# A change to a kernel

A Trainium2 kernel in Tile. Each change is traced through the code before it is run; then its result is given, and at the end why.

## The inputs

From the reference program:

~~~python
kernel_name = 'mk_gnn_preln_d2_gnn_r8_118a41'
~~~

The reference program's inputs, by name, type and shape:

~~~text
x: float32 [12500, 128]
src: int32 [200000]
dst: int32 [200000]
edge_attr_50: float32 [200000, 50]
L0_gnn_W_rel: float32 [128, 128]
L0_gnn_W_root: float32 [128, 128]
L0_gnn_b_rel: float32 [128]
L1_gnn_We1: float32 [50, 128]
L1_gnn_be1: float32 [128]
L1_gnn_We2: float32 [128, 128]
L1_gnn_be2: float32 [128]
L1_gnn_Wn1: float32 [128, 128]
L1_gnn_bn1: float32 [128]
L1_gnn_Wn2: float32 [128, 128]
L1_gnn_bn2: float32 [128]
~~~

## The kernel

This version passes the check below.

~~~python
import math
from contextlib import ExitStack
import concourse.bass as bass
import concourse.tile as tile
from concourse import mybir
from concourse.bass import ds
from concourse.masks import make_identity
from concourse._compat import with_exitstack
F32 = mybir.dt.float32
I32 = mybir.dt.int32
AF = mybir.ActivationFunctionType
ALU = mybir.AluOpType
AX = mybir.AxisListType
PSUM = bass.MemoryType.PSUM
DRAM = bass.MemoryType.DRAM
P = 128
D = 128
GT = 8
GE = GT * P
W = 128
WG = 512
GL = 4
NB = 4
HB = 6
OB = 3
EG = 2
XB = 4
FB = 4
EP = 51
EPS = 1e-5
def batches_of(n_nodes):
    batches = []
    n0 = 0
    while n0 < n_nodes:
        nt = min(NB, (n_nodes - n0) // P)
        rows = P if nt else n_nodes - n0
        nt = max(nt, 1)
        batches.append((n0, rows, nt))
        n0 += rows * nt
    return batches
def last_groups(n_nodes, n_edges):
    ng = -(-n_edges // GE)
    groups = []
    for end in range(NB * P, n_nodes + NB * P, NB * P):
        share = min(end / n_nodes, 1.0)
        edges = share * n_edges + 5 * math.sqrt(n_edges * share * (1 - share)) + 16
        groups.append(min(ng - 1, -(-math.ceil(edges) // GE) - 1))
    return groups
def starts_needed(n_nodes, n_edges):
    ng = -(-n_edges // GE)
    need = [0] * ng
    for b, e in enumerate(last_groups(n_nodes, n_edges)):
        for g in range(e + 1, ng):
            need[g] = min((b + 1) * NB * P, n_nodes)
    return need
@with_exitstack
def kernel_body(
    ctx: ExitStack,
    tc: tile.TileContext,
    n_edges: int,
    x: bass.AP,
    src_t: bass.AP,
    dst_t: bass.AP,
    ef_t: bass.AP,
    need: bass.AP,
    w_rel_t: bass.AP,
    w_root_t: bass.AP,
    b_rel: bass.AP,
    we1: bass.AP,
    be1: bass.AP,
    we2: bass.AP,
    be2: bass.AP,
    wn1: bass.AP,
    bn1: bass.AP,
    wn2: bass.AP,
    bn2: bass.AP,
    out: bass.AP,
):
    nc = tc.nc
    N = x.shape[0]
    EF = we1.shape[0]
    assert EF <= EP == ef_t.shape[0]
    NT = src_t.shape[1]
    NG = NT // GT
    NW = -(-N // WG)
    assert NG <= 512 and N + W <= NW * WG
    ready = last_groups(N, n_edges)
    NBT = len(ready)
    batches = [(b * NB * P, min(NB, -(-(N - b * NB * P) // P))) for b in range(NBT)]
    FG = min(NG, NBT + FB)
    def rows_of(ap, n0, rows, nt):
        return ap[n0 : n0 + rows * nt, :].rearrange("(t p) d -> p t d", p=rows)
    def all_rows(t, rows, nt):
        return t.unsqueeze(1).to_broadcast([P, NB, D])[:rows, :nt, :]
    const = ctx.enter_context(tc.tile_pool(name="const", bufs=1))
    dram = ctx.enter_context(tc.tile_pool(name="dram", bufs=1, space=DRAM))
    def single(shape, name, dtype=F32):
        return const.tile(shape, dtype, name=name)
    h0_d = dram.tile([N, D], F32, name="h0_d")
    h1_d = dram.tile([N, D], F32, name="h1_d")
    agg = single([P, NW * WG], "agg")
    keep = single([P, -(-N // P), D], "keep")
    src_sb = single([P, NT], "src_sb", I32)
    rel = single([P, NG, GT], "rel")
    base_i = single([1, NG], "base_i", I32)
    bad_i = single([1, 1], "bad_i", I32)
    w_root_sb, w_rel_sb = single([D, D], "w_root_sb"), single([D, D], "w_rel_sb")
    we1_sb, we2_sb = single([EF, D], "we1_sb"), single([D, D], "we2_sb")
    wn1_sb, wn2_sb = single([D, D], "wn1_sb"), single([D, D], "wn2_sb")
    be1_sb, bn1_sb = single([D, 1], "be1_sb"), single([D, 1], "bn1_sb")
    be2_sb = single([P, D], "be2_sb")
    b_rel_r, bn2_r = single([1, NB, D], "b_rel_r"), single([1, NB, D], "bn2_r")
    ident, iota = single([P, P], "ident"), single([P, WG], "iota")
    eps, ones_c, ones_r = single([P, 1], "eps"), single([P, 1], "ones_c"), single([1, P], "ones_r")
    zero = single([P, 1], "zero")
    with (
        tc.tile_pool(name="fast", bufs=1) as fp,
        tc.tile_pool(name="fast_ps", bufs=1, space=PSUM) as pp,
    ):
        def many(n, shape, name, dtype=F32):
            return [fp.tile(shape, dtype, name=f"{name}{i}") for i in range(n)]
        base_f, need_f, count = (many(1, [1, NG], n)[0] for n in ("base_f", "need_f", "count"))
        inside_n, = many(1, [P, 1], "inside_n")
        total, = many(1, [1, 2], "total")
        hs = many(HB, [P, GT, D], "hs")
        oh = many(OB, [P, GT, W], "oh")
        ef = many(2, [P, EG * GE], "ef")
        dst_i = ef[1][:, :NT].bitcast(I32).rearrange("p (g t) -> p g t", t=GT)
        hid = many(2, [P, GT * P], "hid")
        st, mv = many(2, [P, NB, 6], "st"), many(2, [P, NB, 2], "mv")
        sd, rs, nm = many(2, [P, NB], "sd"), many(2, [P, NB], "rs"), many(2, [P, NB], "nm")
        stn, mvn = many(3, [P, NB, 6], "stn"), many(3, [P, NB, 2], "mvn")
        sdn, rsn, nmn = (many(3, [P, NB], n) for n in ("sdn", "rsn", "nmn"))
        xt = many(XB, [P, NB, D], "xt")
        hT = many(1, [P, NB, P], "hT")
        h0 = many(3, [P, NB, D], "h0")
        h1 = h0[:2]
        hid2 = many(1, [P, NB * P], "hid2")
        ot = xt[:3]
        assert NT <= EG * GE
        io_b, ap0, ap1, b3 = (pp.tile([P, WG], F32, name=f"bank{i}") for i in range(4))
        hp_b, wp_b = (pp.tile([P, 2 * WG], F32, name=f"pair{i}") for i in range(2))
        io, ap = io_b[:, :W], [ap0[:, :W], ap1[:, :W]]
        op = b3.rearrange("p (t d) -> p t d", d=D)
        wp = wp_b.rearrange("p (t d) -> p t d", d=D)
        tp = wp_b[:, :WG].rearrange("p (t d) -> p t d", d=P)
        rp = wp_b[:, WG:].rearrange("p (t d) -> p t d", d=D)
        b4 = hp_b[:, :WG]
        AB = len(ap)
        V, A, T, G, S = nc.vector, nc.scalar, nc.tensor, nc.gpsimd, nc.sync
        sems, counts, seen, done = {}, {}, {}, {}
        def inc(ins, sem, by=1):
            if sem not in sems:
                sems[sem], counts[sem] = tc.alloc_semaphore(f"s_{sem}"), 0
            ins.then_inc(sems[sem], by)
            counts[sem] += by
            return sem, counts[sem]
        def at(engine, *needs):
            best = {}
            for need_ in needs:
                if need_ is not None:
                    best[need_[0]] = max(best.get(need_[0], 0), need_[1])
            for sem, n in best.items():
                if n > seen.get((engine.engine, sem), 0):
                    seen[engine.engine, sem] = n
                    engine.wait_ge(sems[sem], n)
        tiles_of = [min(GT, -(-(n_edges - g * GE) // P)) for g in range(NG)]
        def fetch(layer, g):
            k = layer * NG + g
            at(G, done["src", 0 if g < 8 else 1], done.get(("ap", k - HB)))
            if layer:
                at(G, *(done["h1 out", b] for b in range(max(0, NBT - 2), NBT)))
            elif g >= FG:
                at(G, *(done["h0 out", b] for b in range(max(0, NBT - 3), NBT)))
            for t in range(tiles_of[g]):
                ins = G.indirect_dma_start(
                    out=hs[k % HB][:, t, :], out_offset=None,
                    in_=h1_d if layer else x if g < FG else h0_d,
                    in_offset=bass.IndirectOffsetOnAxis(
                        ap=src_sb[:, g * GT + t : g * GT + t + 1], axis=0
                    ),
                )
                done["hs", k] = inc(ins, f"hs{k % HB}", 16)
        def compare(layer, g):
            n = tiles_of[g]
            k = layer * NG + g
            at(V, done.get(("ap", k - OB)), done["rel"])
            return V.tensor_tensor(
                oh[k % OB][:, :n, :],
                io.unsqueeze(1).to_broadcast([P, n, W]),
                rel[:, g, :n].unsqueeze(2).to_broadcast([P, n, W]),
                ALU.is_equal,
            )
        def stats(xr, n, rows, st_, mv_, sd_, free):
            at(V, *free)
            for t in range(n):
                ins = V.bn_stats(st_[:rows, t, :], xr[:rows, t, :])
            at(V, inc(ins, "dve"))
            for t in range(n):
                ins = V.bn_aggr(mv_[:rows, t, :], st_[:rows, t, :])
            at(A, inc(ins, "dve"))
            ins = A.activation(sd_[:rows, :n], mv_[:rows, :n, 1], AF.Sqrt, bias=eps[:rows])
            return inc(ins, "act")
        def scales(n, rows, mv_, sd_, rs_, nm_, deviations):
            at(V, deviations)
            ins = V.reciprocal(rs_[:rows, :n], sd_[:rows, :n])
            at(V, inc(ins, "dve"))
            ins = V.scalar_tensor_tensor(
                nm_[:rows, :n], mv_[:rows, :n, 0], -1.0, rs_[:rows, :n], op0=ALU.mult, op1=ALU.mult
            )
            return inc(ins, "dve")
        def normalized(h, xr, n, rows, rs_, nm_):
            for t in range(n):
                ins = A.activation(
                    h[:rows, t, :], xr[:rows, t, :], AF.Relu,
                    bias=nm_[:rows, t : t + 1], scale=rs_[:rows, t : t + 1],
                )
            return inc(ins, "act")
        pending, later, clock = [], [], [0]
        def push(unit):
            clock[0] += 1
            unit[0]()
            while pending:
                pending.pop()()
            pending.append(unit[1])
            while later and later[0][0] <= clock[0]:
                later.pop(0)[1]()
        def norm(g, c):
            n = min(NB, tiles_of[g] - c * NB)
            xr = hs[g % HB][:, c * NB : (c + 1) * NB, :]
            dev = []
            def first():
                dev.append(stats(xr, n, P, st[c], mv[c], sd[c], (done["hs", g], done.get(("h", c)))))
            def second():
                at(A, scales(n, P, mv[c], sd[c], rs[c], nm[c], *dev))
                done["h", c] = done["h of", g] = normalized(xr, xr, n, P, rs[c], nm[c])
            return first, second
        def load(g):
            n = min(EG, NG - g)
            e = ef[g // EG % 2]
            at(S, done.get(("hp", g - EG - 1)), done["inside"])
            ins = S.dma_start(out=e[:EP, : n * GE], in_=ef_t[:, g * GE : (g + n) * GE])
            done["ef", g // EG] = inc(ins, f"ef{g // EG % 2}", 16)
        def hidden(g):
            n = tiles_of[g] * P
            at(T, done["ef", g // EG], done.get(("hid", g - 1)), done["const"])
            e = ef[g // EG % 2][:EF, g % EG * GE : (g % EG + 1) * GE]
            for c in range(0, n, WG):
                m = min(WG, n - c)
                ins = T.matmul(hp_b[:, c : c + m], we1_sb, e[:, c : c + m], start=True, stop=True)
            done["hp", g] = inc(ins, "pe")
            at(A, done["hp", g], done.get(("wp", g - 2)))
            ins = A.activation(hid[g % 2][:, :n], hp_b[:, :n], AF.Silu, bias=be1_sb)
            done["hid", g] = inc(ins, "act")
        def weigh(g):
            n = tiles_of[g]
            at(T, done["hid", g], done.get(("msg", g - 1)), done["keep", NBT - 1])
            for t in range(n):
                ins = T.matmul(
                    wp[:, t, :], hid[g % 2][:, t * P : (t + 1) * P], we2_sb, start=True, stop=True
                )
            done["wp", g] = inc(ins, "pe")
            compare(1, g)
            at(V, done["wp", g])
            w, h = wp[:, :n, :], hs[(NG + g) % HB][:, :n, :]
            ins = V.tensor_add(w, w, be2_sb.unsqueeze(1).to_broadcast([P, n, D]))
            at(V, inc(ins, "dve"), done["hs", NG + g])
            done["msg", g] = inc(V.tensor_mul(h, w, h), "dve")
        def scatter(layer, g):
            k = layer * NG + g
            if layer:
                at(T, done["msg", g])
            else:
                at(T, done["h of", g] if g < FG else done["hs", k], done["oh", k])
            at(T, done.get(("add", k - AB)))
            for t in range(tiles_of[g]):
                ins = T.matmul(
                    ap[k % AB], hs[k % HB][:, t, :], oh[k % OB][:, t, :],
                    start=(t == 0), stop=(t == tiles_of[g] - 1),
                )
            done["ap", k] = inc(ins, "pe")
        firsts = {}
        def add(layer, g):
            k = layer * NG + g
            if g % GL == 0:
                _, firsts[k] = nc.values_load_multi_w_load_instructions(
                    base_i[0:1, g : min(g + GL, NG)],
                    engines=[mybir.EngineType.DVE], min_val=0, max_val=N - 1,
                )
            at(V, done["ap", k], done.get(("add", k - 1)), done["agg"])
            window = agg[:, ds(firsts[k - g % GL][g % GL], W)]
            done["add", k] = inc(V.tensor_add(window, window, ap[k % AB]), "dve")
            return done["add", k]
        def node_dma(b, sb, dram_, sem, load, second=None):
            n0, nt = batches[b]
            whole = min(nt, (N - n0) // P)
            if whole:
                parts = [(S, sb[:, :whole, :], rows_of(dram_, n0, P, whole))]
            else:
                parts = []
            if whole < nt:
                left = N - n0 - whole * P
                parts.append((second or S, sb[:left, whole, :], dram_[n0 + whole * P : N, :]))
            for engine, chip, memory in parts:
                o, i = (chip, memory) if load else (memory, chip)
                last = inc(engine.dma_start(out=o, in_=i), sem, 16)
            return last
        def node_load(b):
            at(S, done.get(("kept", b - XB)))
            done["xt", b] = node_dma(b, xt[b % XB], x, f"xt{b % XB}", True)
        def node_root(b):
            n0, nt = batches[b]
            xr, h, i = xt[b % XB], h0[b % 3], b % 2
            dev = []
            def first():
                dev.append(
                    stats(xr, nt, P, stn[i], mvn[i], sdn[i], (done["xt", b], done.get(("h0", b - 2))))
                )
            def second():
                at(A, scales(nt, P, mvn[i], sdn[i], rsn[i], nmn[i], *dev))
                at(A, done.get(("h0 out", b - 3)), done.get(("tp", b - 3)))
                done["h0", b] = normalized(h, xr, nt, P, rsn[i], nmn[i])
                at(S, done["h0", b])
                done["h0 out", b] = node_dma(b, h, h0_d, f"h0out{b % 3}", False)
                at(T, done["h0", b], done.get(("hT", b - 1)), done["ident"])
                for t in range(nt):
                    ins = T.transpose(tp[:, t, :], h[:, t, :], ident)
                done["tp", b] = inc(ins, "pe")
                later.append((clock[0] + 2, lambda: node_root_b(b)))
            return first, second
        def node_root_b(b):
            n0, nt = batches[b]
            at(A, done["tp", b], done.get(("rp", b - 1)))
            done["hT", b] = inc(A.copy(hT[0][:, :nt, :], tp[:, :nt, :]), "act")
            later.append((clock[0] + 1, lambda: node_root_c(b)))
        def node_root_c(b):
            n0, nt = batches[b]
            at(T, done["hT", b], done.get(("kept", b - 1)), done["const"])
            for t in range(nt):
                ins = T.matmul(rp[:, t, :], hT[0][:, t, :], w_root_sb, start=True, stop=True)
            done["rp", b] = inc(ins, "pe")
            later.append((clock[0] + 2, lambda: node_root_d(b)))
        def node_root_d(b):
            n0, nt = batches[b]
            t0 = n0 // P
            at(V, done["rp", b])
            ins = V.tensor_add(keep[:, t0 : t0 + nt, :], rp[:, :nt, :], xt[b % XB][:, :nt, :])
            done["kept", b] = inc(ins, "dve")
            if b + XB < NBT:
                node_load(b + XB)
        def node_sum(b):
            n0, nt = batches[b]
            t0 = n0 // P
            at(T, done.get(("keep", b - 1)), done["const"], done["ones"])
            T.matmul(op[:, :nt, :], ones_r, b_rel_r[:, :nt, :], start=True, stop=False)
            at(T, done["add", ready[b]])
            for t in range(nt):
                s = n0 + t * P
                ins = T.matmul(
                    op[:, t, :], agg[:, s : s + P], w_rel_sb, start=False, stop=(t == nt - 1)
                )
            done["op", b] = inc(ins, "pe")
            at(V, done["op", b], done["kept", b])
            o = op[:, :nt, :]
            ins = V.tensor_add(o, o, keep[:, t0 : t0 + nt, :])
            done["dev", b] = stats(
                op, nt, P, stn[2], mvn[2], sdn[2], (inc(ins, "dve"), done.get(("h1", b - 1)))
            )
            ins = V.memset(agg[:, n0 : n0 + nt * P], 0.0)
            done["agg"] = inc(ins, "dve")
        def node_norm(b):
            n0, nt = batches[b]
            at(A, scales(nt, P, mvn[2], sdn[2], rsn[2], nmn[2], done["dev", b]))
            if b < 2:
                at(A, *(done["h0 out", b] for b in range(max(0, NBT - 3), NBT)))
            else:
                at(A, done["h1 out", b - 2], done["keep", b - 2])
            done["h1", b] = normalized(h1[b % 2], op, nt, P, rsn[2], nmn[2])
        def node_store(b):
            at(S, done["h1", b])
            if b == NBT - 1:
                at(A, done["h1", b])
            done["h1 out", b] = node_dma(b, h1[b % 2], h1_d, f"h1out{b % 2}", False, A)
        def node_keep(b):
            n0, nt = batches[b]
            t0 = n0 // P
            at(V, done["h1", b])
            ins = V.tensor_add(keep[:, t0 : t0 + nt, :], op[:, :nt, :], h1[b % 2][:, :nt, :])
            done["keep", b] = inc(ins, "dve")
        def node_hidden(b):
            n0, nt = batches[b]
            m = nt * P
            at(T, done["add", NG + ready[b]], done.get(("ot", b - 1)), done["keep", NBT - 1])
            ins = T.matmul(b3[:, :m], wn1_sb, agg[:, n0 : n0 + m], start=True, stop=True)
            at(A, inc(ins, "pe"), done.get(("out mm", b - 1)))
            ins = A.activation(hid2[0][:, :m], b3[:, :m], AF.Silu, bias=bn1_sb)
            done["hid2", b] = inc(ins, "act")
        def node_out(b):
            n0, nt = batches[b]
            t0 = n0 // P
            at(T, done["hid2", b])
            T.matmul(op[:, :nt, :], ones_r, bn2_r[:, :nt, :], start=True, stop=False)
            for t in range(nt):
                ins = T.matmul(
                    op[:, t, :], hid2[0][:, t * P : (t + 1) * P], wn2_sb,
                    start=False, stop=(t == nt - 1),
                )
            done["out mm", b] = inc(ins, "pe")
            at(V, done["out mm", b], done.get(("out", b - 3)))
            o = ot[b % 3][:, :nt, :]
            ins = V.tensor_add(o, op[:, :nt, :], keep[:, t0 : t0 + nt, :])
            done["ot", b] = inc(ins, "dve")
        def node_out_store(b):
            at(S, done["ot", b])
            if b == NBT - 1:
                at(A, done["ot", b])
            done["out", b] = node_dma(b, ot[b % 3], out, f"out{b % 3}", False, A)
        with tc.tile_critical():
            first = min(8, NG) * GT
            done["src", 0] = inc(S.dma_start(out=src_sb[:, :first], in_=src_t[:, :first]), "src0", 16)
            ins = S.dma_start(out=dst_i, in_=dst_t.rearrange("p (g t) -> p g t", t=GT))
            done["dst"] = inc(ins, "dst", 16)
            if first < NT:
                ins = S.dma_start(out=src_sb[:, first:], in_=src_t[:, first:])
            done["src", 1] = inc(ins, "src1", 16) if first < NT else done["src", 0]
            for b in range(min(XB, NBT)):
                node_load(b)
            done["need"] = inc(S.dma_start(out=need_f, in_=need), "need", 16)
            for t, ap_ in (
                (w_root_sb, w_root_t), (b_rel_r, b_rel.unsqueeze(1).to_broadcast([1, NB, D])),
                (w_rel_sb, w_rel_t), (we1_sb, we1), (we2_sb, we2),
                (wn1_sb, wn1), (wn2_sb, wn2), (be1_sb, be1), (bn1_sb, bn1),
                (be2_sb, be2.to_broadcast([P, D])),
                (bn2_r, bn2.unsqueeze(1).to_broadcast([1, NB, D])),
            ):
                done["const"] = inc(S.dma_start(out=t, in_=ap_), "const", 16)
            ins = G.iota(
                iota, pattern=[[1, WG]], base=0, channel_multiplier=0,
                allow_small_or_imprecise_dtypes=True,
            )
            done["iota"] = inc(ins, "pool")
            at(G, inc(G.memset(ident, 0.0), "pool"))
            ins = G.affine_select(
                out=ident, in_=ident, compare_op=ALU.not_equal, fill=1.0, base=0,
                pattern=[[-1, P]], channel_multiplier=1,
            )
            done["ident"] = inc(ins, "pool")
            at(A, inc(V.memset(zero, 0.0), "dve"))
            done["agg"] = inc(A.copy(agg, zero.to_broadcast([P, NW * WG])), "act")
            V.memset(eps, EPS)
            V.memset(ones_c, 1.0)
            done["ones"] = inc(V.memset(ones_r, 1.0), "dve")
            at(A, done["ones"])
            at(V, done["iota"])
            V.tensor_copy(io, iota[:, :W])
            at(V, done["dst"])
            V.tensor_copy(base_i, dst_i[0:1, :, 0])
            ins = V.tensor_copy(base_f, dst_i[0:1, :, 0])
            at(T, inc(ins, "dve"), done["ones"])
            ins = T.matmul(b4[:, :NG], ones_r, base_f, start=True, stop=True)
            base_ps = inc(ins, "pe")
            at(V, base_ps)
            ins = V.tensor_sub(rel, dst_i, b4[:, :NG].unsqueeze(2).to_broadcast([P, NG, GT]))
            done["rel"] = inc(ins, "dve")
            def check_a():
                room = ef[0][:, :NT].rearrange("p (g t) -> p g t", t=GT)
                at(V, done["rel"], done["need"])
                ins = V.tensor_scalar(room, rel, 0.0, None, op0=ALU.is_ge)
                at(V, inc(ins, "dve"))
                ins = V.scalar_tensor_tensor(room, rel, float(W), room, op0=ALU.is_lt, op1=ALU.mult)
                at(V, inc(ins, "dve"))
                V.tensor_reduce(inside_n, room, AX.XY, ALU.add)
                ins = V.tensor_tensor(count, base_f, need_f, ALU.is_lt)
                at(V, inc(ins, "dve"))
                ins = V.tensor_reduce(total[:, 1:2], count, AX.X, ALU.add)
                at(T, inc(ins, "dve"))
                ins = T.matmul(b4[0:1, :1], ones_c, inside_n, start=True, stop=True)
                done["inside"] = inc(ins, "pe")
            def check_b():
                at(V, done["inside"])
                ins = V.tensor_scalar(total[:, 0:1], b4[0:1, :1], -1.0, float(n_edges), op0=ALU.mult, op1=ALU.add)
                at(V, inc(ins, "dve"))
                ins = V.tensor_add(total[:, 0:1], total[:, 0:1], total[:, 1:2])
                at(V, inc(ins, "dve"))
                done["checked"] = inc(V.tensor_copy(bad_i, total[:, 0:1]), "dve")
            beside = {0: {}, 1: {}}
            def plan(layer, g, what):
                beside[layer].setdefault(min(max(g, 0), NG), []).append(what)
            for layer, parts in (
                (0, (node_sum, node_norm, node_keep, node_store)),
                (1, (node_hidden, node_out, node_out_store)),
            ):
                begin = 0 if layer else FG
                for b in range(NBT):
                    begin = max(begin, ready[b] + 1)
                    for i, part in enumerate(parts):
                        plan(layer, begin + i, lambda b=b, part=part: part(b))
                    begin += len(parts) - 1
            plan(0, FG, check_a)
            plan(0, FG + 1, check_b)
            for g in range(0, min(2 * EG, NG), EG):
                plan(0, max(NG - 8, FG + 2), lambda g=g: load(g))
            for g in range(min(2, NG)):
                plan(0, max(NG - 7, FG + 2), lambda g=g: hidden(g))
            nothing = (lambda: None, lambda: None)
            for layer in range(2):
                fetch(layer, 0)
                if layer:
                    weigh(0)
                else:
                    done["oh", 0] = inc(compare(0, 0), "dve")
                for g in range(NG):
                    k = layer * NG + g
                    if g + 1 < NG:
                        fetch(layer, g + 1)
                    if not layer:
                        if g + 1 < NG:
                            compared = compare(0, g + 1)
                            if not g:
                                done["oh", 1] = inc(compared, "dve")
                        if g < FG:
                            for c in range(-(-tiles_of[g] // NB)):
                                push(norm(g, c))
                            push(node_root(g) if g < NBT else nothing)
                        if g:
                            done["oh", k + 1] = add(0, g - 1)
                        scatter(0, g)
                    else:
                        if g:
                            add(1, g - 1)
                        if 2 * EG <= g + 3 < NG and (g + 3) % EG == 0:
                            load(g + 3)
                        if g + 2 < NG:
                            hidden(g + 2)
                        scatter(1, g)
                        if g + 1 < NG:
                            weigh(g + 1)
                    for what in beside[layer].get(g, ()):
                        what()
                add(layer, NG - 1)
                for what in beside[layer].get(NG, ()):
                    what()
            G.drain()
            for b in range(max(0, NBT - 3), NBT):
                at(S, done["out", b])
    with (
        tc.tile_pool(name="slow", bufs=1) as sp,
        tc.tile_pool(name="slow_ps", bufs=1, space=PSUM) as pp,
    ):
        def norm_relu(xt, rows, nt):
            st = sp.tile([P, NB, 6], F32, name="st")
            mv = sp.tile([P, NB, 2], F32, name="mv")
            for t in range(nt):
                nc.vector.bn_stats(st[:rows, t, :], xt[:rows, t, :])
                nc.vector.bn_aggr(mv[:rows, t, :], st[:rows, t, :])
            sd = sp.tile([P, NB], F32, name="sd")
            nc.scalar.activation(sd[:rows, :nt], mv[:rows, :nt, 1], AF.Sqrt, bias=eps[:rows])
            rs = sp.tile([P, NB], F32, name="rs")
            nc.vector.reciprocal(rs[:rows, :nt], sd[:rows, :nt])
            nm = sp.tile([P, NB], F32, name="nm")
            nc.vector.scalar_tensor_tensor(
                nm[:rows, :nt], mv[:rows, :nt, 0], -1.0, rs[:rows, :nt], op0=ALU.mult, op1=ALU.mult
            )
            h = sp.tile([P, NB, D], F32, name="h")
            for t in range(nt):
                nc.scalar.activation(
                    h[:rows, t, :], xt[:rows, t, :], AF.Relu,
                    bias=nm[:rows, t : t + 1], scale=rs[:rows, t : t + 1],
                )
            return h
        def all_edges(h_d, weighted):
            nc.vector.memset(agg, 0.0)
            with tc.For_i(0, NG, 1) as g:
                idx = sp.tile([P, GT], I32, name="idx")
                nc.sync.dma_start(out=idx, in_=src_t[:, ds(g * GT, GT)])
                to_i = sp.tile([P, GT], I32, name="to_i")
                nc.sync.dma_start(out=to_i, in_=dst_t[:, ds(g * GT, GT)])
                to = sp.tile([P, GT], F32, name="to")
                nc.vector.tensor_copy(to, to_i)
                hs = sp.tile([P, GT, D], F32, name="hs")
                for t in range(GT):
                    nc.gpsimd.indirect_dma_start(
                        out=hs[:, t, :], out_offset=None, in_=h_d,
                        in_offset=bass.IndirectOffsetOnAxis(ap=idx[:, t : t + 1], axis=0),
                    )
                if weighted:
                    ef = sp.tile([EF, GE], F32, name="ef")
                    nc.sync.dma_start(out=ef, in_=ef_t[:EF, ds(g * GE, GE)])
                    for c in range(0, GT, NB):
                        hp = pp.tile([P, NB * P], F32, name="hp")
                        nc.tensor.matmul(
                            hp, we1_sb, ef[:, c * P : (c + NB) * P], start=True, stop=True
                        )
                        hid = sp.tile([P, NB * P], F32, name="hid")
                        nc.scalar.activation(hid, hp, AF.Silu, bias=be1_sb)
                        wp = pp.tile([P, NB, D], F32, name="wp")
                        for t in range(NB):
                            nc.tensor.matmul(
                                wp[:, t, :], hid[:, t * P : (t + 1) * P], we2_sb,
                                start=True, stop=True,
                            )
                        msg = sp.tile([P, NB, D], F32, name="msg")
                        nc.vector.tensor_add(msg, wp, all_rows(be2_sb, P, NB))
                        nc.vector.tensor_mul(hs[:, c : c + NB, :], msg, hs[:, c : c + NB, :])
                for w in range(NW):
                    off = sp.tile([P, GT], F32, name="off")
                    nc.vector.tensor_scalar_add(off, to, float(-w * WG))
                    oh = sp.tile([P, GT, WG], F32, name="oh")
                    nc.vector.tensor_tensor(
                        oh,
                        iota.unsqueeze(1).to_broadcast([P, GT, WG]),
                        off.unsqueeze(2).to_broadcast([P, GT, WG]),
                        ALU.is_equal,
                    )
                    ap = pp.tile([P, WG], F32, name="ap")
                    for t in range(GT):
                        nc.tensor.matmul(
                            ap, hs[:, t, :], oh[:, t, :], start=(t == 0), stop=(t == GT - 1)
                        )
                    part = agg[:, w * WG : (w + 1) * WG]
                    nc.vector.tensor_add(part, part, ap)
        bad = nc.values_load(bad_i[0:1, 0:1], min_val=0, max_val=NT * P + NG)
        with tc.If(bad > 0):
            for n0, rows, nt in batches_of(N):
                xt = sp.tile([P, NB, D], F32, name="xt")
                nc.sync.dma_start(out=xt[:rows, :nt, :], in_=rows_of(x, n0, rows, nt))
                h = norm_relu(xt, rows, nt)
                nc.sync.dma_start(out=rows_of(h0_d, n0, rows, nt), in_=h[:rows, :nt, :])
                tp = pp.tile([P, NB, P], F32, name="tp")
                for t in range(nt):
                    nc.tensor.transpose(tp[:, t, :rows], h[:rows, t, :], ident[:rows, :rows])
                hT = sp.tile([P, NB, P], F32, name="hT")
                nc.scalar.copy(hT[:, :nt, :rows], tp[:, :nt, :rows])
                rp = pp.tile([P, NB, D], F32, name="rp")
                nc.tensor.matmul(
                    rp[:rows, :nt, :], ones_r[:, :rows], b_rel_r[:, :nt, :], start=True, stop=False
                )
                for t in range(nt):
                    nc.tensor.matmul(
                        rp[:rows, t, :], hT[:, t, :rows], w_root_sb, start=False, stop=(t == nt - 1)
                    )
                nc.vector.tensor_add(
                    keep[:rows, n0 // P : n0 // P + nt, :], rp[:rows, :nt, :], xt[:rows, :nt, :]
                )
            all_edges(h0_d, False)
            for n0, rows, nt in batches_of(N):
                op = pp.tile([P, NB, D], F32, name="op")
                for t in range(nt):
                    s = n0 + t * rows
                    nc.tensor.matmul(
                        op[:rows, t, :], agg[:, s : s + rows], w_rel_sb, start=True, stop=True
                    )
                kt = keep[:rows, n0 // P : n0 // P + nt, :]
                nc.vector.tensor_add(kt, op[:rows, :nt, :], kt)
                h = norm_relu(keep[:, n0 // P : n0 // P + nt, :], rows, nt)
                nc.sync.dma_start(out=rows_of(h1_d, n0, rows, nt), in_=h[:rows, :nt, :])
                nc.vector.tensor_add(kt, kt, h[:rows, :nt, :])
            all_edges(h1_d, True)
            for n0, rows, nt in batches_of(N):
                m = rows * nt
                hp = pp.tile([P, NB * P], F32, name="hp")
                nc.tensor.matmul(hp[:, :m], wn1_sb, agg[:, n0 : n0 + m], start=True, stop=True)
                hid = sp.tile([P, NB * P], F32, name="hid")
                nc.scalar.activation(hid[:, :m], hp[:, :m], AF.Silu, bias=bn1_sb)
                op = pp.tile([P, NB, D], F32, name="op")
                nc.tensor.matmul(
                    op[:rows, :nt, :], ones_r[:, :rows], bn2_r[:, :nt, :], start=True, stop=False
                )
                for t in range(nt):
                    nc.tensor.matmul(
                        op[:rows, t, :], hid[:, t * rows : (t + 1) * rows], wn2_sb,
                        start=False, stop=(t == nt - 1),
                    )
                ot = sp.tile([P, NB, D], F32, name="ot")
                nc.vector.tensor_add(
                    ot[:rows, :nt, :], op[:rows, :nt, :], keep[:rows, n0 // P : n0 // P + nt, :]
                )
                nc.sync.dma_start(out=rows_of(out, n0, rows, nt), in_=ot[:rows, :nt, :])
def kernel(**inputs):
    import numpy as np
    import concourse.bacc as bacc
    from concourse.bass_utils import run_bass_kernel_spmd
    a = {k: np.asarray(v) for k, v in inputs.items()}
    n_edges = a["src"].shape[0]
    pad = -n_edges % GE
    def by_tile(v, fill):
        return np.pad(v, (0, pad), constant_values=fill).reshape(-1, P).T
    arrays = {
        "x": a["x"],
        "src_t": by_tile(a["src"], 0),
        "dst_t": by_tile(a["dst"], -1),
        "ef_t": np.pad(a["edge_attr_50"].T, ((0, EP - a["edge_attr_50"].shape[1]), (0, pad))),
        "need": np.array([starts_needed(a["x"].shape[0], n_edges)], np.float32),
        "w_rel_t": a["L0_gnn_W_rel"].T,
        "w_root_t": a["L0_gnn_W_root"].T,
        "b_rel": a["L0_gnn_b_rel"].reshape(1, -1),
        "we1": a["L1_gnn_We1"],
        "be1": a["L1_gnn_be1"].reshape(-1, 1),
        "we2": a["L1_gnn_We2"],
        "be2": a["L1_gnn_be2"].reshape(1, -1),
        "wn1": a["L1_gnn_Wn1"],
        "bn1": a["L1_gnn_bn1"].reshape(-1, 1),
        "wn2": a["L1_gnn_Wn2"],
        "bn2": a["L1_gnn_bn2"].reshape(1, -1),
    }
    arrays = {f"in_{k}": np.ascontiguousarray(v) for k, v in arrays.items()}
    nc = bacc.Bacc("TRN2", target_bir_lowering=False, num_devices=1)
    args = [
        nc.dram_tensor(k, v.shape, mybir.dt.from_np(v.dtype), kind="ExternalInput").ap()
        for k, v in arrays.items()
    ]
    args.append(nc.dram_tensor("out_x", a["x"].shape, F32, kind="ExternalOutput").ap())
    with tile.TileContext(nc) as tc:
        kernel_body(tc, n_edges, *args)
    r = run_bass_kernel_spmd(nc, [arrays], core_ids=[0])
    return r.results[0]["out_x"]
~~~

## The check

Each version is built for the chip and then run in the instruction-level simulator with its race detector on. The run must end, and the outputs must be finite and agree with the reference within bounds. A version can fail by a data race, a semaphore race, a deadlock, NaN or inf, wrong values, a read of memory that it has not written, or a refusal by the build. The simulator fills memory that was never written with NaN and refuses most reads of bytes that still belong to an earlier tile. Tile gives a tile its slot at its first write; tiles of one tag take their slots in the order in which the code first writes them, while other ready work may be reordered; a deadlock over slots is found when the kernel is built.

## Change 1, to the kernel above

~~~diff
--- before.py
+++ after.py
@@ -26,6 +26,7 @@
 EG = 2
 XB = 4
 FB = 4
+FL = 4
 EP = 51
 EPS = 1e-5
 def batches_of(n_nodes):
@@ -165,6 +166,7 @@
                     seen[engine.engine, sem] = n
                     engine.wait_ge(sems[sem], n)
         tiles_of = [min(GT, -(-(n_edges - g * GE) // P)) for g in range(NG)]
+        flight = []
         def fetch(layer, g):
             k = layer * NG + g
             at(G, done["src", 0 if g < 8 else 1], done.get(("ap", k - HB)))
@@ -173,6 +175,8 @@
             elif g >= FG:
                 at(G, *(done["h0 out", b] for b in range(max(0, NBT - 3), NBT)))
             for t in range(tiles_of[g]):
+                if t:
+                    at(G, flight[-FL] if len(flight) >= FL else None)
                 ins = G.indirect_dma_start(
                     out=hs[k % HB][:, t, :], out_offset=None,
                     in_=h1_d if layer else x if g < FG else h0_d,
@@ -181,6 +185,7 @@
                     ),
                 )
                 done["hs", k] = inc(ins, f"hs{k % HB}", 16)
+                flight.append(done["hs", k])
         def compare(layer, g):
             n = tiles_of[g]
             k = layer * NG + g
~~~

### Trace

1. The diff, hunk by hunk.
 - Hunk 1 adds the constant `FL = 4`. It touches no buffer.
 - Hunk 2 adds the Python list `flight = []`, which `fetch` shares across both layers.
 - Hunk 3 adds, for `t >= 1`, `at(G, flight[-FL] if len(flight) >= FL else None)` before each `G.indirect_dma_start`. These are new GpSimd waits on the semaphores `s_hs0` to `s_hs5`.
 - Hunk 4 appends `done["hs", k]`, a pair (semaphore name, count), after each gather. No tile, bank, tag or shape changes.

2. Legality. `at` skips `None`, and otherwise calls `engine.wait_ge(sems[sem], n)` on the GpSimd queue, as existing calls do. The name `hs0` is in `sems` before any use, since `inc` creates it before the append. Closed.

3. First trips, k = 0, with `tiles_of[0]` = 8 for a graph of at least 1024 edges.
 - t = 0: no new wait. The gather goes out, count (hs0, 16).
 - t = 1, 2, 3: the list has length 1, 2, 3, so `None`. Counts are 32, 48, 64.
 - t = 4: the length is 4 and `flight[-4]` is (hs0, 16). GpSimd waits `s_hs0 >= 16`.
 - t = 5: `flight[-4]` is (hs0, 32). t = 6: 48. t = 7: 64. After t = 7 the count is 128.

4. Can GpSimd wait on something it has not yet issued? `flight[-4]` is always an earlier gather, already in the queue, and a gather needs nothing from a later one. `seen` only suppresses waits on values already waited for. The new waits delay GpSimd until earlier gathers land, and those do not depend on later work. No cycle: closed for deadlock.

5. Which increments can meet `s_hs0 >= 16` at t = 4? Gathers 0, 1, 2 and 3 of group 0 are all in flight, each adding 16 to `s_hs0` through `inc(ins, f"hs{k % HB}", 16)`, and nothing has waited between them. Each writes a different column block, `hs[0][:, t, :]`. The Trainium skill, in its page on DMA bandwidth and descriptors, says that a DMA's 16 increments come from engines that finish independently, and that with two DMAs in flight on one semaphore a wait for the first can pass on increments of the later one. It asks for one semaphore per in-flight slot. So 16 can be made from parts of gathers 0 to 3, or from gather 1 alone.

6. Could the common GpSimd queue order the gathers? The same page states that placing DMAs on one queue does not order their completion and that nothing orders them across engines. The suspicion does not close: the wait at 16 is not tied to gather 0.

7. Middle trip, k = 1. At t = 1 the list ends with group 0's t = 5, 6, 7 and group 1's t = 0, so `flight[-4]` is (hs0, 96), while the gathers that carry `s_hs0` to 112 and 128 are in flight. The same defect appears. At t = 3 the target is (hs0, 128), the whole outstanding count, which is well defined. At t = 4 it is (hs1, 16) with four `hs1` gathers outstanding: ambiguous again. The last group of layer 1 repeats this if it has at least two tiles.

8. How do the old waits on these semaphores fare? `norm` waits through `done["hs", g]`, and `scatter` and `weigh` through `done["hs", k]`. By then the dictionary holds the group's last count, 128 for a full first group. All eight gathers must land for that, and reuse of the slot k + 6 follows `done.get(("ap", k - HB))`, so those waits have one meaning. The passing code never waits on a partial count of `hs`; the first partial ones come from this change.

9. Does the ambiguous wait spoil data? It guards no read or write: `hs` columns are disjoint, and consumers still wait for full counts. Values should be intact and no memory race follows. The fault lies in the wait itself, which the race detector examines separately from memory.

10. Remaining places. The slow path does not call `fetch`. The `G.drain()` at the end is unaffected. Layer 1 keeps its waits on `h1 out`. Nothing else was moved.

11. Weighing. Deadlock, values and memory accesses close. What remains is `wait_ge(s_hs0, 16)` before the fifth gather of group 0, with four unordered gathers incrementing `s_hs0`. It is there on every schedule and is the first new wait emitted. The forecast is a report of a semaphore race there. The residual doubt is whether the detector treats gathers from one queue as ordered.

Verdict before the run: it fails with a semaphore race (chance of passing: 10 in 100).

### Result

The version failed with a semaphore race.

~~~text
SemaphoreRace: Pool (I-207) waits for semaphore $113 s_hs0 >= 16, which can be met by Pool (I-195) (incremented it to 16) and also by Pool (I-204) (incremented it to 64): on hardware the wait may pass after either.
~~~

## Trying a fix

Step 5, with step 6, found it: I-207 is the wait at `t = 4` from `flight[-FL]`; I-195 (to 16) is group 0's first gather, I-204 (to 64) its fourth. Step 7 shows the repeats. The one shared wait must always ask for the whole issued count.

~~~diff
--- before.py
+++ after.py
@@ -176,6 +176,6 @@
                 at(G, *(done["h0 out", b] for b in range(max(0, NBT - 3), NBT)))
             for t in range(tiles_of[g]):
-                if t:
-                    at(G, flight[-FL] if len(flight) >= FL else None)
+                if t % FL == 0:
+                    at(G, flight[-1] if flight else None)
                 ins = G.indirect_dma_start(
                     out=hs[k % HB][:, t, :], out_offset=None,
~~~

Waits at `t = 0` and `t = 4` now ask for the latest gather's count: 64, then 128 for a full first group. Every issued increment on that semaphore is needed, and later gathers follow the wait. At most four gathers remain in flight, also across groups and layers. A short last group is awaited at its own total. The waits concern only earlier gathers, so no cycle arises; consumers keep full counts. A hidden second fault is the remaining, small risk. Chance of passing: 93 in 100.

The patched version passed the check.

The run confirms that the check accepts the two changed lines together; neither was tested alone, and the patched version was not run on a chip. The patch cures the fault but adds more order than the cap needs: gathers go out in batches of four, not through a sliding window, and the wait at `t = 0`, which `if t` had left out, ends the overlap with the previous group's last gathers.

## Why change 1 failed

The deciding rule is about increments that a wait did not count: they are safe when ordered after the wait, or after the increments that it counted. The Trainium skill's page on DMA bandwidth and descriptors adds that a shared queue does not order completions. Before the change, the shared `hs` semaphores were safe because consumers waited only for a group's full count, and the next gathers on that semaphore, those of group `k + 6`, were issued only after `done["ap", k]`, which comes after those waits.

On a chip the wait could pass early (not run), so the limit on gathers in flight would be loose. No data depends on it: the columns are disjoint, consumers wait for full counts, and the original had no such limit. Only the checker objects.

The trace in hindsight. The forecast before the run of change 1 was right; steps 5 and 6 decided it. The result settles the doubt in step 11: the detector does not take the increments of `s_hs0` by these gathers from one queue as ordered. Step 9, that values stay intact, rests on the code and was not tested by that run, which reports only the semaphore race. The wider ambiguity in step 7 was not reported separately either; the patched version removes it by waiting only for the full issued count, at `t` = 0 and `t` = 4.

To carry over. When a change adds a wait for a count, look for every increment of the same semaphore that the count leaves out, and check that it is ordered after the wait or after the increments that the wait counted. Two ways to get that order are to wait for the full issued total and issue later DMAs only after the wait, or to give each in-flight slot its own semaphore, waited for before reuse.
